# A change to a kernel

A Trainium2 kernel in raw Bass. Each change is traced through the code before it is run; then its result is given, and at the end why.

## The inputs

From the reference program:

~~~python
kernel_name = 'mk_xattn_ffn_d4_seqx_r4_e49ff5'
~~~

The reference program's inputs, by name, type and shape:

~~~text
x: float32 [8, 256, 256]
ctx_2048: float32 [8, 256, 512]
mask_BxS2_if0: int32 [8, 256]
mask_BxS2_fk1: float32 [8, 256]
L0_xattn_W_in: float32 [256, 256]
L0_xattn_b_in: float32 [256]
L0_xattn_g_res: float32 [256]
L0_xattn_g_init: float32 [512]
L0_ffn_g_info: float32 [12, 2, 256]
L0_ffn_W_qkv: float32 [256, 768]
L0_ffn_W_proj: float32 [256, 256]
L0_ffn_b_proj: float32 [256]
L1_xattn_w_qkv: float32 [768, 256]
L1_xattn_w_proj: float32 [256, 256]
L1_xattn_b_proj: float32 [256]
L1_ffn_router_w: float32 [8, 256]
L1_ffn_w1: float32 [256, 3072]
L1_ffn_w2: float32 [3072, 256]
L2_xattn_Wq: float32 [256, 1024]
L2_xattn_Wkv: float32 [512, 2048]
L2_xattn_null_kv: float32 [2, 64]
L2_xattn_Wout: float32 [1024, 256]
L2_xattn_ln_scale: float32 [256]
L2_xattn_ln_bias: float32 [256]
L2_ffn_k0: bool [512, 1024]
L2_ffn_k1: bool [1024, 1024]
L2_ffn_k2: bool [1024, 256]
L2_ffn_s0: float32 []
L2_ffn_s1: float32 []
L2_ffn_s2: float32 []
L3_xattn_W_src: float32 [512, 512]
L3_xattn_b_src: float32 [512]
L3_xattn_W_tgt: float32 [256, 256]
L3_xattn_b_tgt: float32 [256]
L3_xattn_W_out: float32 [256, 512]
L3_xattn_b_out: float32 [256]
L3_ffn_in_proj_w: float32 [768, 256]
L3_ffn_in_proj_b: float32 [768]
L3_ffn_out_proj_w: float32 [256, 256]
L3_ffn_out_proj_b: float32 [256]
L3_ffn_ln1_g: float32 [256]
L3_ffn_ln1_b: float32 [256]
L3_ffn_ln2_g: float32 [256]
L3_ffn_ln2_b: float32 [256]
L3_ffn_wg: float32 [256, 8]
L3_ffn_w1: float32 [8, 256, 1024]
L3_ffn_b1: float32 [8, 1024]
L3_ffn_w2: float32 [8, 1024, 256]
L3_ffn_b2: float32 [8, 256]
~~~

## The kernel

This version passes the check below. Parts that the changes do not touch are left out, as marked.

~~~python
from contextlib import ExitStack
import math
import numpy as np
import concourse.bass as bass
from concourse import mybir
STAGES = 8
F32 = mybir.dt.float32
BF16 = mybir.dt.bfloat16
I32 = mybir.dt.int32
U32 = mybir.dt.uint32
U8 = mybir.dt.uint8
ALU = mybir.AluOpType
# ... lines 13 to 15 left out
B, N, D = 8, 256, 256
T = B * N
P = 128
KD = D // P
# ... lines 20 to 22 left out
KC = DC // P
# ... lines 24 to 60 left out
def build(nc, A, out):
    top = ExitStack()
    with top:
        g = Program()
        g.nc, g.A = nc, A
        def sb(name, shape, dt=F32, ctx=top):
            return ctx.enter_context(nc.sbuf_tensor(name, shape, dt))
# ... lines 68 to 76 left out
        g.sb, g.sem = sb, sem
        g.bank = [top.enter_context(nc.psum_tensor(f"bank{i}", [P, 512], F32)) for i in range(8)]
        g.X = sb("X", [P, KD, T])
        g.XN = sb("XN", [P, KD, T])
# ... lines 81 to 147 left out
def layer_norm_phase(g, tag, src=None, dst=None, gain=None, shift=None, resid=None, rms_gain=None, eps=None,
# ... lines 149 to 155 left out
    S = Program()
    (S.mean_ready, S.centred, S.squared, S.var_ready, S.std_ready, S.rstd_ready, S.spread, S.normed) = (
        g.sem(f"{tag}_{n}") for n in names)
# ... lines 159 to 161 left out
    with nc.Block() as block:
# ... lines 163 to 208 left out
        def _(v):
            with v.Fori(0, NG // 2) as pair:
# ... lines 211 to 233 left out
                for j in range(2):
                    v.wait_ge(S.spread, gi + j + 1)
                    for k in range(KD):
# ... lines 237 to 248 left out
                        else:
                            done = v.scalar_tensor_tensor(g.ln_sq[:, j, k], g.ln_cent[:, j, k], gain[:, k:k + 1],
# ... lines 251 to 260 left out
def depool_layer(g):
    nc, A = g.nc, g.A
    ident, iota, chan = g.c("ident"), g.c("iota"), g.c("chan")
    with ExitStack() as ctx:
        sb = lambda n, s, dt=F32: g.sb("dp_" + n, s, dt, ctx)
        W = sb("W", [P, KD, D])
        bias = sb("bias", [P, KD])
# ... lines 268 to 341 left out
        with nc.Block() as block:
# ... lines 343 to 395 left out
            def _(pe):
                with pe.Fori(0, NG) as gi:
                    pe.wait_ge(us, 5 * gi + 5)
                    for m in range(KD):
# ... lines 400 to 402 left out
                        for bb in range(2):
                            for c in range(2):
                                mm = pe.matmul(g.bank[m][:, bb * N:(bb + 1) * N], u[:, 2 * bb + c, m * P:(m + 1) * P],
                                               gd[:, c, bb * N:(bb + 1) * N], start=False,
# ... lines 407 to 419 stand in the diff
    FILLS = NB
    HF = 256 // dh
    RF = HF // (2 * per)
    FB = heads // HF
    OC = heads * dh // P
# ... lines 425 to 431 stand in the diff
    spreadS = sb("spread", [P, 2, 512])
    outT = sb("outT", [P, OC, N])
    (scored, maxed, exped, turned, copied_v, copied_a, ready, freed_v, freed_a, valued, inverted, widened, scaled) = (
        g.sem(f"{tag}_{n}") for n in ("scored", "maxed", "exped", "turned", "copied_by_vector", "copied_by_scalar",
                                      "shared_ready", "freed_by_vector", "freed_by_scalar", "valued", "inverted",
                                      "widened", "scaled"))
    ld = [g.sem(f"{tag}_loaded{j}") for j in range(2)] if n_loads else None
    S = [g.bank[u] for u in range(4)]
# ... lines 440 to 449 left out
    if reg is not None:
# ... lines 451 to 457 left out
        rout = sb("rout", [P, KD, REG])
# ... lines 459 to 481 stand in the diff
            return front[use[2]][0]
# ... lines 483 to 485 left out
    ready_at, freed_at, counts = {}, {}, {"v": 0, "a": 0}
    for n, use in enumerate(order):
        ready_at[use] = n + 1
        counts[freer(use)] += 1
        freed_at[use] = counts[freer(use)]
    def wait_freed(eng, use):
# ... lines 492 to 500 stand in the diff
    with nc.Block() as block:
# ... lines 502 to 524 left out
        def _(pe):
            pe.wait_ge(wl, 16 * n_weights)
            def scores(n):
                b, r = divmod(n, R)
                if r == 0:
# ... lines 530 to 546 stand in the diff
            def turn(n, f):
                fill = FILLS * n + f
                last = f if NB == 4 else 2 * f + 1
                pe.wait_ge(exped, 4 * n + last + 1)
                if fill >= 2:
                    pe.wait_ge(copied_v if f % 2 == 0 else copied_a, (fill - 2) // 2 + 1)
                for j in range(4):
                    u, blk = (f, j) if NB == 4 else (2 * f + j // 2, j % 2)
# ... lines 555 to 580 stand in the diff
            def shared(use):
# ... lines 582 to 637 left out
                mm.then_inc(ready, 1)
            for use in first:
                shared(use)
# ... lines 641 to 672 stand in the diff
                    return
                bank = shared_bank(use)
                if use[0] == "reg":
                    act.wait_ge(reg_maxed, use[1] + 1)
                    e = act.activation(rp[:], bank[0:RN, 0:N], ACT.Exp, bias=rst[:, 0:1], accum_out=rst[:, 1:2])
                else:
                    act.wait_ge(ready, ready_at[use])
                    if use[0] == "front":
                        e = front[use[2]][2](act, bank, use[1])
                    elif use[0] == "spread":
                        e = act.activation(spreadS[:, use[1] % 2], bank[:], ACT.Copy)
                    else:
                        e = act.activation(pnT[:], bank[0:heads, 0:N], ACT.Copy)
                e.then_inc(freed_a, 1)
            for use in first:
                shared(use)
            for n in range(NR + 3):
# ... lines 690 to 703 stand in the diff
            def maxima(n, u):
                v.wait_ge(scored, 4 * n + u + 1)
                v.tensor_reduce(nmax[:, n % 2, u], S[u][:, 0:W].rearrange("p (h k) -> p h k", h=per),
# ... lines 707 to 713 stand in the diff
                v.reciprocal(inv[:, f % 2], sums[:, f % 2]).then_inc(inverted, 1)
# ... lines 715 to 718 left out
                if null is not None:
                    b, fb = divmod(f, FB)
                    v.wait_ge(inverted, f + 1)
                    v.wait_ge(null_taken, RF * (f + 1))
                    v.tensor_tensor(pn[:, b % 2, :, fb * HF:(fb + 1) * HF].rearrange("p i (r a) -> p i r a", a=2),
                                    pnull[:, f % 2].rearrange("p r i a -> p i r a"),
                                    inv[:, f % 2].rearrange("p i (r a) -> p i r a", a=2), ALU.mult)\
# ... lines 726 to 732 stand in the diff
                if reg is not None:
                    wait_freed(v, ("reg", b, 3))
                    v.wait_ge(scaled, 2 * f + 1)
                    v.tensor_tensor(outT[:, :, 0:REG], outT[:, :, 0:REG], rout[:], ALU.add).then_inc(scaled, 1)
# ... lines 737 to 744 left out
            def shared(use):
                bank = shared_bank(use)
                if use[0] == "reg" and use[2] == 0:
                    v.wait_ge(ready, ready_at[use])
                    v.tensor_reduce(rst[:, 0:1], bank[0:RN, 0:N], AX.X, ALU.max, negate=True).then_inc(reg_maxed, 1)
                if freer(use) != "v":
                    return
                v.wait_ge(ready, ready_at[use])
                if use[0] == "front":
                    e = front[use[2]][2](v, bank, use[1])
                elif use[0] == "project":
                    e = finish(v, bank, use[1])
                elif use[0] == "null_product":
                    e = v.tensor_copy(nvw[:], bank[0:heads, 0:D])
                elif use[2] == 1:
                    e = v.tensor_copy(rpT[:].rearrange("p c n -> p (c n)"), bank[:, 0:2 * RN])
                elif use[2] == 2:
                    e = v.scalar_tensor_tensor(ro[:], bank[0:RN, 0:N], rst[:, 2:3], g.c("regblk")[0:RN, :],
                                               ALU.mult, ALU.mult)
                else:
                    e = v.tensor_copy(rout[:].rearrange("p m r -> p (m r)"), bank[:, 0:KD * REG])
                e.then_inc(freed_v, 1)
                if use[0] == "reg" and use[2] == 1:
                    v.wait_ge(freed_a, freed_at[("reg", use[1], 0)])
                    v.reciprocal(rst[:, 2:3], rst[:, 1:2]).then_inc(reg_inverted, 1)
                    v.wait_ge(reg_inverted, use[1] + 1)
            for use in first:
# ... lines 772 to 786 stand in the diff
                    scale((n - 2) // RF)
def register_attention_layer(g):
    nc, A = g.nc, g.A
    with ExitStack() as ctx:
        sb = lambda n, s, dt=F32: g.sb("ra_" + n, s, dt, ctx)
        Wqkv = sb("Wqkv", [P, KD, 3 * D])
        Wp = sb("Wp", [P, KD, D])
        bias = sb("bias", [P, KD])
        wl, wp = g.sem("rs_weights"), g.sem("ra_weights")
# ... lines 796 to 918 left out
        qz = sb("qz", [P, 2, 2, KD, N])
        kk = sb("k", [P, 2, KD, N])
        vz = sb("vz", [P, 2, 2, 2 * D])
        vv = sb("v", [P, 2, 2, D])
        rmask = sb("rmask", [2, 16 * REG], BF16)
        made, cleared = g.sem("ra_made"), g.sem("ra_cleared")
        with nc.Block() as block:
# ... lines 926 to 929 left out
                v.memset(rmask[0:1], 0.0).then_inc(made, 1)
# ... lines 931 to 938 stand in the diff
        def k_of(h, i, b):
            s = 32 * ((h % 8) // 2)
            return kk[s:s + 32, b % 2, h // 8, :]
        def mask(i, b, hs):
            r = 32 * ((hs[0] % 8) // 2)
# ... lines 944 to 951 stand in the diff
        for m in range(KD):
            for k in range(chunks):
                mm = pe.matmul(bank[:, m * N:(m + 1) * N], W[:, k, m * P:(m + 1) * P], outT[:, k],
                               start=(k == 0), stop=(k == chunks - 1 and extra is None))
            if extra is not None:
                mm = pe.matmul(bank[:, m * N:(m + 1) * N], extra[0][:, m * P:(m + 1) * P], extra[1][:],
                               start=False, stop=True)
        return mm
    return product
def add_to_stream(g, bias):
    def finish(v, bank, b):
        for m in range(KD):
            x = g.X[:, m, b * N:(b + 1) * N]
            f = v.scalar_tensor_tensor(x, bank[:, m * N:(m + 1) * N], bias[:, m:m + 1], x, ALU.add, ALU.add)
# ... lines 966 to 1000 stand in the diff
    nc, A = g.nc, g.A
    with ExitStack() as ctx:
        sb = lambda n, s, dt=F32: g.sb("ca_" + n, s, dt, ctx)
        Wqkv = sb("Wqkv", [P, KD, 3 * D])
        Wp = sb("Wp", [P, KD, D])
        bias = sb("bias", [P, KD])
        qz = sb("qz", [P, 2, 2, KD, N])
        kk = sb("k", [P, 2, KD, 2 * N])
        vv = sb("v", [P, 2, 4, 2 * D])
        wl, zeroed = g.sem("ca_weights"), g.sem("ca_zeroed")
# ... lines 1011 to 1014 left out
        def prepare(po):
            for j in range(2):
                po.memset(vv[:, j, 2:4], 0.0).then_inc(zeroed, 1)
            po.wait_ge(zeroed, 2)
        layer_norm_phase(g, "n1x", prefetch=prefetch, prepare=prepare)
        def load(sp, b):
            yield sp.dma_start(kk[:, b % 2, :, 0:N], feature_rows(A["ctx"][0:D, b * N:(b + 1) * N]))
# ... lines 1022 to 1038 stand in the diff
    nc, A = g.nc, g.A
    E, WIDTHS = 8, [256] * 4 + [512] * 4
# ... lines 1041 to 1046 left out
        sb = lambda n, s, dt=F32: g.sb("rf_" + n, s, dt, ctx)
# ... lines 1048 to 1062 left out
        hh = sb("hh", [P, 3, GT])
        wl, xc, rp, ee, rv, cp, cc, hp, ra, rcd, hd, y, done = (g.sem("rf_" + n) for n in (
            "weights", "group_copied", "logits", "exp", "route_step", "spread", "spread_copied", "hidden", "relu",
            "weighted", "squared", "output", "group_done"))
# ... lines 1067 to 1180 left out
def null_attention_layer(g):
    nc, A = g.nc, g.A
    H, DH = 16, 64
    INNER = H * DH
    IC = INNER // P
    with ExitStack() as outer:
        gain = g.sb("na_gain", [P, KD], F32, outer)
        shift = g.sb("na_shift", [P, KD], F32, outer)
        with ExitStack() as ctx:
            sb = lambda n, s, dt=F32: g.sb("na_" + n, s, dt, ctx)
            Wq = sb("Wq", [P, KD, INNER])
            Wkv = sb("Wkv", [P, KC, 2 * INNER])
            Wo = sb("Wo", [P, IC, D])
            cxT = sb("cxT", [P, 2, KC, N])
# ... lines 1195 to 1209 left out
            def prepare(po):
                po.wait_ge(nkl, 32)
                for j in range(2):
                    po.tensor_copy(kk[:, j, :, N], nk[:]).then_inc(placed, 1)
                po.wait_ge(placed, 2)
            layer_norm_phase(g, "n2x", prefetch=prefetch, prepare=prepare)
# ... lines 1216 to 1236 stand in the diff
                    def v_product(pe, bank, b, t=t, half=half):
                        for k in range(KC):
                            mm = pe.matmul(bank[:], cxT[:, b % 2, k, t * P:(t + 1) * P],
                                           Wkv[:, k, INNER + half * 512:INNER + (half + 1) * 512],
                                           start=(k == 0), stop=(k == KC - 1))
                        return mm
                    def v_take(eng, bank, b, t=t, half=half):
# ... lines 1244 to 1253 stand in the diff
                             lambda h: ((h % 4) // 2, (h % 2) * DH, DH, True, True),
                             project(Wo, IC), finish, wl, 6, load=load, n_loads=1, load_after=load_after,
                             null={"values": nv, "out": Wo})
# ... lines 1257 to 1270 left out
        sb = lambda n, s, dt=F32: g.sb("sf_" + n, s, dt, ctx)
# ... lines 1272 to 1306 left out
        xc, st, sp0, hp, ha, s1, hs, y, done = (g.sem("sf_" + n) for n in (
            "group_copied", "x_split", "x_parts", "hidden", "relu", "h_split", "h_parts", "output", "group_done"))
# ... lines 1309 to 1369 left out
def masked_attention_layer(g):
    nc, A = g.nc, g.A
    H, DH = 8, 32
    with ExitStack() as ctx:
        sb = lambda n, s, dt=F32: g.sb("ma_" + n, s, dt, ctx)
        Ws = sb("Ws", [P, KC, 2 * D])
        Wt = sb("Wt", [P, KD, D])
        Wo = sb("Wo", [P, 2 * KD, D])
        bs = sb("bs", [P, 4])
        bt = sb("bt", [P, KD])
        bo = sb("bo", [P, KD])
        bv = sb("bv", [1, D])
        mrow = sb("mrow", [P, T])
        mrows = sb("mrows", [P, T])
        mcol = sb("mcol", [P, T // P])
        drop = sb("drop", [P, T], BF16)
        cxT = sb("cxT", [P, 2, KC, N])
        qq = sb("q", [P, 2, KD, N])
        kk = sb("k", [P, 2, KD, N])
        vv = sb("v", [P, 3, 2, D])
        wl, ml, st = g.sem("ma_weights"), g.sem("mk_loaded"), g.sem("mk_step")
        def prefetch(sp):
# ... lines 1392 to 1399 left out
            sp.dma_start(bv[:], A["L3_xattn_b_src"][D:2 * D].unsqueeze(0)).then_inc(wl, 16)
        def prepare(po):
            po.wait_ge(ml, 32)
            po.tensor_scalar(drop[:], mrow[:], 0.0, -BIG, ALU.is_equal, ALU.mult).then_inc(st, 1)
            po.tensor_scalar(mrows[:], mrow[:], DH ** -0.5, None, ALU.mult).then_inc(st, 1)
            po.wait_ge(st, 2)
# ... lines 1406 to 1442 stand in the diff
        def product(pe, bank, outT, b, extra):
            for m in range(KD):
                for k in range(2 * KD):
                    mm = pe.matmul(bank[:, m * N:(m + 1) * N], Wo[:, k, m * P:(m + 1) * P],
# ... lines 1447 to 1453 stand in the diff
                         lambda h: (h // 4, (h % 4) * DH, DH, True, True),
                         product, add_to_stream(g, bo), wl, 7, mask=mask, load=load, n_loads=1, load_after=load_after)
def position_attention_layer(g):
    nc, A = g.nc, g.A
    H, DH, NP = 4, 64, 16
    with ExitStack() as outer:
# ... lines 1460 to 1462 left out
        with ExitStack() as ctx:
            sb = lambda n, s, dt=F32: g.sb("pa_" + n, s, dt, ctx)
            W = sb("W", [P, KD, 3 * D])
            Wo = sb("Wo", [P, KD, D])
            bi = sb("bi", [P, 6])
            bo = sb("bo", [P, KD])
            bv = sb("bv", [1, D])
# ... lines 1470 to 1483 left out
            def prepare(po):
                for half in range(2):
                    r = 64 * half
                    po.tensor_copy(pq[r:r + NP], g.c("posq")[0:NP, :]).then_inc(made, 1)
                    for c in range(2):
# ... lines 1489 to 1517 stand in the diff
            def finish(v, bank, b):
                for m in range(KD):
                    for i in range(2):
                        c0 = m * N + i * P
                        o = Y[:, m].rearrange("p (l n) -> p l n", l=B)[:, :, (2 * b + i) * NP:(2 * b + i + 1) * NP]
                        f = v.scalar_tensor_tensor(o, bank[:, c0:c0 + P].rearrange("p (l n) -> p l n", l=B),
                                                   bo[:, m:m + 1], g.XN[:, m, b * N + i * P:b * N + (i + 1) * P]
                                                   .rearrange("p (l n) -> p l n", l=B), ALU.add, ALU.add)
# ... lines 1526 to 1532 stand in the diff
                             lambda h: (h // 2, (h % 2) * DH, DH, True, True),
# ... lines 1534 to 1820 left out
~~~

## The check

Each version is built for the chip and then run in the instruction-level simulator with its race detector on. The run must end, and the outputs must be finite and agree with the reference within bounds. A version can fail by a data race, a semaphore race, a deadlock, NaN or inf, wrong values, a read of memory that it has not written, or a refusal by the build. The simulator fills memory that was never written with NaN and refuses most reads of bytes that still belong to an earlier tile.

## Change 1, to the kernel above

~~~diff
--- before.py
+++ after.py
@@ -407,13 +407,15 @@
                                                stop=(c == 1 and bb == 1), skip_group_check=True)
                     mm.then_inc(mm2, 1)
                     pe.wait_ge(done, gi + 1)
-def attention_stream(g, ctx, tag, heads, dh, rounds, keys, front, q_of, k_of, v_of, slot_of, project, finish, wl,
-                     n_weights, mask=None, own_keys=False, load=None, n_loads=0, load_after=None, null=None, reg=None):
+def attention_stream(g, ctx, tag, heads, dh, groups, keys, front, front_at, q_of, k_of, v_of, slot_of, project, finish,
+                     wl, n_weights, mask=None, own_keys=False, load=None, n_loads=0, load_after=None, null=None, reg=None):
     nc = g.nc
     ident = g.c("ident")
-    R = len(rounds)
+    GA = len(groups[0])
+    VR = 2 if GA == 4 else 1
+    R = VR * len(groups)
     NR = B * R
-    per = len(rounds[0][0])
+    per = len(groups[0][0])
     W = per * keys
     KC = 1 if own_keys else keys // P
     NB = per * KC
@@ -425,7 +427,7 @@
     sb = lambda n, s, dt=F32: g.sb(f"{tag}_{n}", s, dt, ctx)
     nmax = sb("nmax", [P, 2, 4, per])
     prob = sb("prob", [P, 2, 4, W])
-    pT = sb("pT", [P, 2, 2 * NB, 2, P])
+    pT = sb("pT", [P, 2, GA * NB, 2, P])
     sums = sb("sums", [P, 2, 2, HF])
     inv = sb("inv", [P, 2, 2, HF])
     wide = sb("wide", [P, 2, 2, HF, dh])
@@ -459,23 +461,28 @@
         reg_made, reg_maxed, reg_inverted = (g.sem(f"{tag}_{n}") for n in ("reg_queries", "reg_maxed", "reg_inverted"))
     def local(h):
         return h % HF
+    def unit(n, u):
+        r = n % R
+        return (r % 2, u, groups[r // 2][u]) if GA == 4 else (u // 2, u % 2, groups[r][u % 2])
+    def values_due(n):
+        return 2 <= n <= NR + 1 and (n - 2) % VR == VR - 1
     first = [("null_product",)] if null is not None else []
     first += [("front", 0, k) for k in range(len(front))]
     slots = []
     for n in range(NR + 3):
         b, r = divmod(n, R)
         uses = []
+        if 2 <= n < NR + 2 and (n - 2) % RF == RF - 1:
+            uses.append(("spread", (n - 2) // RF))
         if n >= R + 2 and (n - R - 2) % R == 0:
             uses.append(("project", (n - R - 2) // R))
-        if n >= 2 and n < NR + 2 and (n - 2) % RF == RF - 1:
-            uses.append(("spread", (n - 2) // RF))
         if null is not None and n >= R + 1 and (n - R - 1) % R == 0:
             uses.append(("null", (n - R - 1) // R))
         if reg is not None and n < NR:
             uses.append(("reg", b, r))
         if b + 1 < B:
-            uses += [("front", b + 1, k) for k in range(len(front)) if k * R // len(front) == r]
-        slots.append([uses[p::FILLS + 1] for p in range(FILLS + 1)])
+            uses += [("front", b + 1, k) for k in range(len(front)) if front_at[k] == r]
+        slots.append([uses[2::3], uses[0::3], uses[1::3]])
     order = first + [use for iteration in slots for slot in iteration for use in slot]
     def freer(use):
         if use[0] == "front":
@@ -492,9 +499,9 @@
         eng.wait_ge(freed_v if freer(use) == "v" else freed_a, freed_at[use])
     def wait_front(eng, b):
         for who in "va":
-            last = [("front", b, k) for k in range(len(front)) if front[k][0] == who]
-            if last:
-                wait_freed(eng, last[-1])
+            taken = [("front", b, k) for k in range(len(front)) if front[k][0] == who]
+            if taken:
+                wait_freed(eng, max(taken, key=lambda use: freed_at[use]))
     def shared_bank(use):
         n = ready_at[use] - 1
         return g.bank[n % 4] if n < len(first) else M
@@ -530,17 +537,18 @@
                     wait_front(pe, b)
                     if n_loads:
                         pe.wait_ge(ld[b % 2], 16 * n_loads * (b // 2 + 1))
-                for i in range(2):
-                    for a in range(2):
+                for u0 in range(0, 4, GA):
+                    for u in range(u0, u0 + GA):
+                        i, a, hs = unit(n, u)
                         if n > 0:
-                            pe.wait_ge(exped, 4 * (n - 1) + 2 * i + a + 1)
+                            pe.wait_ge(exped, 4 * (n - 1) + u + 1)
                         if mask is not None:
-                            ml, mr = mask(i, b, rounds[r][a])
-                            pe.matmul(S[2 * i + a][:, 0:W], ml, mr, start=True, stop=False, skip_group_check=True)
+                            ml, mr = mask(i, b, hs)
+                            pe.matmul(S[u][:, 0:W], ml, mr, start=True, stop=False, skip_group_check=True)
                     for hh in range(per):
-                        for a in range(2):
-                            h = rounds[r][a][hh]
-                            mm = pe.matmul(S[2 * i + a][:, hh * keys:(hh + 1) * keys], q_of(h, i, b), k_of(h, i, b),
+                        for u in range(u0, u0 + GA):
+                            i, a, hs = unit(n, u)
+                            mm = pe.matmul(S[u][:, hh * keys:(hh + 1) * keys], q_of(hs[hh], i, b), k_of(hs[hh], i, b),
                                            start=(mask is None), stop=(hh == per - 1), skip_group_check=True)
                             if hh == per - 1:
                                 mm.then_inc(scored, 1)
@@ -555,26 +563,26 @@
                     c0 = (blk // KC) * keys + (blk % KC) * P
                     mm = pe.transpose(TB[f % 2][:, j * P:(j + 1) * P], prob[:, n % 2, u, c0:c0 + P], ident)
                 mm.then_inc(turned, 1)
-            def values(n):
-                b, r = divmod(n, R)
-                f, r2 = divmod(n, RF)
-                fills = FILLS * n + FILLS
+            def values(w):
+                b, r = divmod(VR * w, R)
+                f = VR * w // RF
+                fills = FILLS * VR * (w + 1)
                 pe.wait_ge(copied_v, fills // 2)
                 pe.wait_ge(copied_a, fills // 2)
-                if r2 == 0 and f > 0:
+                if VR * w % RF == 0 and f > 0:
                     pe.wait_ge(scaled, f if reg is None else 2 * (f - 1) + 1)
                 for hh in range(per):
                     for c in range(2 if own_keys else KC):
-                        for a in range(2):
-                            h = rounds[r][a][hh]
+                        for a in range(GA):
+                            h = groups[r // VR][a][hh]
                             m, s, rows, begins, ends = slot_of(h)
                             if own_keys:
                                 o = O[s:s + rows, m * N + c * P:m * N + (c + 1) * P]
-                                p = pT[:, n % 2, a * NB + hh, c]
+                                p = pT[:, w % 2, a * NB + hh, c]
                                 begin = end = True
                             else:
                                 o = O[s:s + rows, m * N:(m + 1) * N]
-                                p = pT[:, n % 2, a * NB + hh * KC + c].rearrange("p i q -> p (i q)")
+                                p = pT[:, w % 2, a * NB + hh * KC + c].rearrange("p i q -> p (i q)")
                                 begin, end = begins and c == 0, ends and c == KC - 1
                             mm = pe.matmul(o, v_of(h, c, b), p, start=begin, stop=end, skip_group_check=True)
                 mm.then_inc(valued, 1)
@@ -641,32 +649,48 @@
             for n in range(NR + 3):
                 if n < NR:
                     scores(n)
-                for p in range(FILLS + 1):
-                    for use in slots[n][p]:
+                for use in slots[n][0]:
+                    shared(use)
+                if 1 <= n <= NR:
+                    turn(n - 1, 0)
+                    turn(n - 1, 1)
+                if FILLS == 4:
+                    if values_due(n):
+                        values((n - 2) // VR)
+                    else:
+                        for use in slots[n][1]:
+                            shared(use)
+                    if 1 <= n <= NR:
+                        turn(n - 1, 2)
+                        turn(n - 1, 3)
+                    if values_due(n):
+                        for use in slots[n][1]:
+                            shared(use)
+                else:
+                    for use in slots[n][1]:
                         shared(use)
-                    if p < FILLS and 1 <= n <= NR:
-                        turn(n - 1, p)
-                if 2 <= n <= NR + 1:
-                    values(n - 2)
+                    if values_due(n):
+                        values((n - 2) // VR)
+                for use in slots[n][2]:
+                    shared(use)
         @block.scalar
         def _(act):
             act.wait_ge(wl, 16 * n_weights)
             def exps(n, u):
-                b, r = divmod(n, R)
-                i, a = divmod(u, 2)
+                i, a, hs = unit(n, u)
                 f = n // RF
                 act.wait_ge(maxed, 4 * n + u + 1)
                 if null is not None and n >= 2:
                     act.wait_ge(null_taken, n - 1)
                 for hh in range(per):
-                    hl = local(rounds[r][a][hh])
+                    hl = local(hs[hh])
                     e = act.activation(prob[:, n % 2, u, hh * keys:(hh + 1) * keys],
                                        S[u][:, hh * keys:(hh + 1) * keys], ACT.Exp, bias=nmax[:, n % 2, u, hh:hh + 1],
                                        accum_out=sums[:, f % 2, i, hl:hl + 1])
                 e.then_inc(exped, 1)
             def copy_turned(n, f):
                 act.wait_ge(turned, FILLS * n + f + 1)
-                o = pT[:, n % 2, (f % 2) * NB:(f % 2 + 1) * NB, f // 2] if NB == 4 else pT[:, n % 2, :, f]
+                o = pT[:, n // 2 % 2, 4 * f:4 * f + 4, n % 2] if GA == 4 else pT[:, n % 2, :, f]
                 act.activation(o, TB[f % 2][:].rearrange("p (j q) -> p j q", j=4), ACT.Copy).then_inc(copied_a, 1)
             def shared(use):
                 if freer(use) != "a":
@@ -690,14 +714,32 @@
                 if n < NR:
                     exps(n, 0)
                     exps(n, 1)
-                for p in range(FILLS + 1):
-                    for use in slots[n][p]:
+                for use in slots[n][0]:
+                    shared(use)
+                if FILLS == 4:
+                    if 1 <= n <= NR:
+                        copy_turned(n - 1, 1)
+                    if n < NR:
+                        exps(n, 2)
+                        exps(n, 3)
+                    if not values_due(n):
+                        for use in slots[n][1]:
+                            shared(use)
+                    if 1 <= n <= NR:
+                        copy_turned(n - 1, 3)
+                    if values_due(n):
+                        for use in slots[n][1]:
+                            shared(use)
+                else:
+                    if n < NR:
+                        exps(n, 2)
+                        exps(n, 3)
+                    if 1 <= n <= NR:
+                        copy_turned(n - 1, 1)
+                    for use in slots[n][1]:
                         shared(use)
-                    if p % 2 == 0 and p < FILLS and n < NR:
-                        for u in ((2 + p // 2,) if FILLS == 4 else (2, 3)):
-                            exps(n, u)
-                    if p % 2 == 1 and 1 <= n <= NR:
-                        copy_turned(n - 1, p)
+                for use in slots[n][2]:
+                    shared(use)
         @block.vector
         def _(v):
             v.wait_ge(wl, 16 * n_weights)
@@ -707,7 +749,7 @@
                                 AX.X, ALU.max, negate=True).then_inc(maxed, 1)
             def copy_turned(n, f):
                 v.wait_ge(turned, FILLS * n + f + 1)
-                o = pT[:, n % 2, (f % 2) * NB:(f % 2 + 1) * NB, f // 2] if NB == 4 else pT[:, n % 2, :, f]
+                o = pT[:, n // 2 % 2, 4 * f:4 * f + 4, n % 2] if GA == 4 else pT[:, n % 2, :, f]
                 v.tensor_copy(o, TB[f % 2][:].rearrange("p (j q) -> p j q", j=4)).then_inc(copied_v, 1)
             def invert(f):
                 v.wait_ge(exped, 4 * RF * (f + 1))
@@ -726,7 +768,7 @@
                      .then_inc(null_scaled, 1)
             def scale(f):
                 b, fb = divmod(f, FB)
-                v.wait_ge(valued, RF * (f + 1))
+                v.wait_ge(valued, RF // VR * (f + 1))
                 wait_freed(v, ("spread", f))
                 v.tensor_tensor(outT[:, 2 * fb:2 * fb + 2].rearrange("p m q -> p (m q)"), O[:], spreadS[:, f % 2],
                                 ALU.mult).then_inc(scaled, 1)
@@ -772,15 +814,31 @@
                 shared(use)
             for n in range(NR + 3):
                 if n < NR:
-                    for u in range(4):
+                    for u in range(2 if FILLS == 4 else 4):
                         maxima(n, u)
                     if reg is not None and n % R == 0:
                         reg_queries(n // R)
-                for p in range(FILLS + 1):
-                    for use in slots[n][p]:
+                for use in slots[n][0]:
+                    shared(use)
+                if 1 <= n <= NR:
+                    copy_turned(n - 1, 0)
+                if FILLS == 4:
+                    if n < NR:
+                        maxima(n, 2)
+                        maxima(n, 3)
+                    if not values_due(n):
+                        for use in slots[n][1]:
+                            shared(use)
+                    if 1 <= n <= NR:
+                        copy_turned(n - 1, 2)
+                    if values_due(n):
+                        for use in slots[n][1]:
+                            shared(use)
+                else:
+                    for use in slots[n][1]:
                         shared(use)
-                    if p % 2 == 0 and p < FILLS and 1 <= n <= NR:
-                        copy_turned(n - 1, p)
+                for use in slots[n][2]:
+                    shared(use)
                 if 1 <= n <= NR and (n - 1) % RF == RF - 1:
                     invert((n - 1) // RF)
                 if 2 <= n <= NR + 1 and (n - 2) % RF == RF - 1:
@@ -931,8 +989,8 @@
             @block.gpsimd
             def _(po):
                 po.memset(vz[:], 0.0).then_inc(cleared, 1)
-        front = qkv_front(g, Wqkv, qz, g.c("even16"), lambda b: kk[:, b % 2], lambda b, t: vz[:, b % 2, t],
-                          lambda b, t: vv[:, b % 2, t])
+        front = qkv_front(g, Wqkv, qz, g.c("even16"), lambda b: kk[:, b % 2], lambda b: vz[:, b % 2],
+                          lambda b: vv[:, b % 2])
         def q_of(h, i, b):
             s = 32 * ((h % 8) // 2)
             return qz[s:s + 32, b % 2, h % 2, h // 8, i * P:(i + 1) * P]
@@ -944,8 +1002,8 @@
             return qm[r:r + 2, b * N + i * P:b * N + (i + 1) * P], km[r:r + 2, b].rearrange("c r n -> c (r n)")
         reg = {"q_mask": rmask[:], "k_mask": lambda b: km[0:2, b, 0], "k": lambda k, b: kk[:, b % 2, k],
                "v": lambda c, b: vv[:, b % 2, c], "q": lambda s, b: qz[:, b % 2, s, :, 0:REG]}
-        attention_stream(g, ctx, "ra", 16, 16, [[[4 * r, 4 * r + 1], [4 * r + 2, 4 * r + 3]] for r in range(4)], N,
-                         front, q_of, k_of, lambda h, c, b: vz[:, b % 2, c, 32 * h:32 * h + 32], pair_slot,
+        groups = [[[8 * m + 2 * a, 8 * m + 2 * a + 1] for a in range(4)] for m in range(2)]
+        attention_stream(g, ctx, "ra", 16, 16, groups, N, front, (0, 2, 3), q_of, k_of, lambda h, c, b: vz[:, b % 2, c, 32 * h:32 * h + 32], pair_slot,
                          project(Wp, KD), add_to_stream(g, bias), wp, 2, mask=mask, reg=reg)
 def project(W, chunks):
     def product(pe, bank, outT, b, extra):
@@ -966,35 +1024,35 @@
         return f
     return finish
 def qkv_front(g, Wqkv, qz, even, keys_of, values_of, plain_values_of=None):
-    front = []
-    for m in range(2 * KD):
-        def product(pe, bank, b, m=m):
+    def two_chunks(first):
+        def product(pe, bank, b):
+            for m in range(KD):
+                for k in range(KD):
+                    mm = pe.matmul(bank[:, m * N:(m + 1) * N], Wqkv[:, k, (first + m) * P:(first + m + 1) * P],
+                                   g.XN[:, k, b * N:(b + 1) * N], start=(k == 0), stop=(k == KD - 1))
+            return mm
+        return product
+    def take_queries(v, bank, b):
+        for s in range(2):
+            o = v.tensor_scalar(qz[:, b % 2, s].rearrange("p m n -> p (m n)"), bank[:], even[:, s:s + 1], None, ALU.mult)
+        return o
+    def take_keys(act, bank, b):
+        return act.activation(keys_of(b), bank[:].rearrange("p (m n) -> p m n", m=KD), ACT.Copy)
+    def value_product(pe, bank, b):
+        for t in range(2):
             for k in range(KD):
-                mm = pe.matmul(bank[:, 0:N], Wqkv[:, k, m * P:(m + 1) * P], g.XN[:, k, b * N:(b + 1) * N],
-                               start=(k == 0), stop=(k == KD - 1))
-            return mm
-        def take(eng, bank, b, m=m):
-            if m < KD:
-                for s in range(2):
-                    o = eng.tensor_scalar(qz[:, b % 2, s, m], bank[:, 0:N], even[:, s:s + 1], None, ALU.mult)
-                return o
-            return eng.activation(keys_of(b)[:, m - KD], bank[:, 0:N], ACT.Copy)
-        front.append(("v" if m < KD else "a", product, take, False))
-    for t in range(2):
-        def product(pe, bank, b, t=t):
-            for k in range(KD):
-                mm = pe.matmul(bank[:, 0:D], g.XN[:, k, b * N + t * P:b * N + (t + 1) * P], Wqkv[:, k, 2 * D:3 * D],
-                               start=(k == 0), stop=(k == KD - 1))
-            return mm
-        def take(eng, bank, b, t=t):
-            pairs = values_of(b, t).rearrange("p (a x) -> p a x", x=64)
-            of = bank[:, 0:D].rearrange("p (a x) -> p a x", x=32)
-            if plain_values_of is not None:
-                eng.tensor_copy(plain_values_of(b, t), bank[:, 0:D])
-            eng.tensor_copy(pairs[:, :, 0:16], of[:, :, 0:16])
-            return eng.tensor_copy(pairs[:, :, 48:64], of[:, :, 16:32])
-        front.append(("v", product, take, False))
-    return front
+                mm = pe.matmul(bank[:, t * D:(t + 1) * D], g.XN[:, k, b * N + t * P:b * N + (t + 1) * P],
+                               Wqkv[:, k, 2 * D:3 * D], start=(k == 0), stop=(k == KD - 1))
+        return mm
+    def take_values(v, bank, b):
+        pairs = values_of(b).rearrange("p t (a x) -> p (t a) x", x=64)
+        of = bank[:].rearrange("p (a x) -> p a x", x=32)
+        if plain_values_of is not None:
+            v.tensor_copy(plain_values_of(b), bank[:].rearrange("p (t d) -> p t d", t=2))
+        v.tensor_copy(pairs[:, :, 0:16], of[:, :, 0:16])
+        return v.tensor_copy(pairs[:, :, 48:64], of[:, :, 16:32])
+    return [("v", two_chunks(0), take_queries, False), ("a", two_chunks(KD), take_keys, False),
+            ("v", value_product, take_values, False)]
 def pair_slot(h):
     return h // 8, 32 * ((h % 8) // 2), 32, h % 2 == 0, h % 2 == 1
 def context_attention_layer(g):
@@ -1022,17 +1080,16 @@
             yield sp.dma_start(vv[:, b % 2, 0:2],
                                A["ctx_values"][b * N:(b + 1) * N, :].rearrange("(t p) d -> p t d", p=P))
         def load_after(sp, b, ready, ready_at, valued, R):
-            sp.wait_ge(valued, R * (b + 1))
-        front = qkv_front(g, Wqkv, qz, g.c("even16"), lambda b: kk[:, b % 2, :, N:2 * N], lambda b, t: vv[:, b % 2, 2 + t])
+            sp.wait_ge(valued, R // 2 * (b + 1))
+        front = qkv_front(g, Wqkv, qz, g.c("even16"), lambda b: kk[:, b % 2, :, N:2 * N], lambda b: vv[:, b % 2, 2:4])
         def q_of(h, i, b):
             s = 32 * ((h % 8) // 2)
             return qz[s:s + 32, b % 2, h % 2, h // 8, i * P:(i + 1) * P]
         def k_of(h, i, b):
             s = 32 * ((h % 8) // 2)
             return kk[s:s + 32, b % 2, h // 8, :]
-        rounds = [[[8 * m + 4 * half + odd], [8 * m + 4 * half + 2 + odd]]
-                  for m in range(2) for odd in range(2) for half in range(2)]
-        attention_stream(g, ctx, "ca", 16, 16, rounds, 2 * N, front, q_of, k_of,
+        groups = [[[8 * m + 2 * a + odd] for a in range(4)] for m in range(2) for odd in range(2)]
+        attention_stream(g, ctx, "ca", 16, 16, groups, 2 * N, front, (0, 4, 6), q_of, k_of,
                          lambda h, c, b: vv[:, b % 2, c, 32 * h:32 * h + 32], pair_slot,
                          project(Wp, KD), add_to_stream(g, bias), wl, 3, load=load, n_loads=2, load_after=load_after)
 def routed_ffn_layer(g):
@@ -1216,21 +1273,25 @@
             def load(sp, b):
                 yield sp.dma_start(cxT[:, b % 2], feature_rows(A["ctx"][:, b * N:(b + 1) * N]))
             front = []
-            for m in range(IC):
-                def q_product(pe, bank, b, m=m):
-                    for k in range(KD):
-                        mm = pe.matmul(bank[:, 0:N], Wq[:, k, m * P:(m + 1) * P], g.XN[:, k, b * N:(b + 1) * N],
-                                       start=(k == 0), stop=(k == KD - 1))
+            for m0 in range(0, IC, 2):
+                def q_product(pe, bank, b, m0=m0):
+                    for m in range(2):
+                        for k in range(KD):
+                            mm = pe.matmul(bank[:, m * N:(m + 1) * N], Wq[:, k, (m0 + m) * P:(m0 + m + 1) * P],
+                                           g.XN[:, k, b * N:(b + 1) * N], start=(k == 0), stop=(k == KD - 1))
                     return mm
-                def q_take(eng, bank, b, m=m):
-                    return eng.tensor_scalar(qq[:, b % 2, m], bank[:, 0:N], DH ** -0.5, None, ALU.mult)
-                def k_product(pe, bank, b, m=m):
-                    for k in range(KC):
-                        mm = pe.matmul(bank[:, 0:N], Wkv[:, k, m * P:(m + 1) * P], cxT[:, b % 2, k],
-                                       start=(k == 0), stop=(k == KC - 1))
+                def q_take(eng, bank, b, m0=m0):
+                    return eng.tensor_scalar(qq[:, b % 2, m0:m0 + 2].rearrange("p m n -> p (m n)"), bank[:], DH ** -0.5,
+                                             None, ALU.mult)
+                def k_product(pe, bank, b, m0=m0):
+                    for m in range(2):
+                        for k in range(KC):
+                            mm = pe.matmul(bank[:, m * N:(m + 1) * N], Wkv[:, k, (m0 + m) * P:(m0 + m + 1) * P],
+                                           cxT[:, b % 2, k], start=(k == 0), stop=(k == KC - 1))
                     return mm
-                def k_take(eng, bank, b, m=m):
-                    return eng.activation(kk[:, b % 2, m, 0:N], bank[:, 0:N], ACT.Copy)
+                def k_take(eng, bank, b, m0=m0):
+                    return eng.activation(kk[:, b % 2, m0:m0 + 2, 0:N], bank[:].rearrange("p (m n) -> p m n", m=2),
+                                          ACT.Copy)
                 front += [("v", q_product, q_take, False), ("a", k_product, k_take, True)]
             for t in range(2):
                 for half in range(2):
@@ -1244,10 +1305,11 @@
                         return eng.tensor_copy(vv[:, b % 2, t, half * 512:(half + 1) * 512], bank[:])
                     front.append(("v", v_product, v_take, True))
             def load_after(sp, b, ready, ready_at, valued, R):
-                sp.wait_ge(ready, ready_at[("front", b, len(front) - 1)])
+                sp.wait_ge(ready, max(ready_at[("front", b, k)] for k in range(len(front))))
             def finish(v, bank, b):
                 return v.tensor_copy(g.XN[:, :, b * N:(b + 1) * N], bank[:].rearrange("p (m n) -> p m n", m=KD))
             attention_stream(g, ctx, "na", H, DH, [[[2 * r], [2 * r + 1]] for r in range(H // 2)], N + 1, front,
+                             [k * 8 // 12 for k in range(12)],
                              lambda h, i, b: qq[(h % 2) * DH:(h % 2 + 1) * DH, b % 2, h // 2, i * P:(i + 1) * P],
                              lambda h, i, b: kk[(h % 2) * DH:(h % 2 + 1) * DH, b % 2, h // 2, :],
                              lambda h, c, b: vv[:, b % 2, c, h * DH:(h + 1) * DH],
@@ -1406,37 +1468,43 @@
         layer_norm_phase(g, "n3x", prefetch=prefetch, prepare=prepare)
         def load(sp, b):
             yield sp.dma_start(cxT[:, b % 2], feature_rows(A["ctx"][:, b * N:(b + 1) * N]))
-        front = []
-        for m in range(KD):
-            def q_product(pe, bank, b, m=m):
+        def q_product(pe, bank, b):
+            for m in range(KD):
                 for k in range(KD):
-                    mm = pe.matmul(bank[:, 0:N], Wt[:, k, m * P:(m + 1) * P], g.XN[:, k, b * N:(b + 1) * N],
-                                   start=(k == 0), stop=(k == KD - 1))
-                return mm
-            def q_take(eng, bank, b, m=m):
-                return eng.scalar_tensor_tensor(qq[:, b % 2, m], bank[:, 0:N], bt[:, m:m + 1],
-                                                mrows[:, b * N:(b + 1) * N], ALU.add, ALU.mult)
-            def k_product(pe, bank, b, m=m):
+                    mm = pe.matmul(bank[:, m * N:(m + 1) * N], Wt[:, k, m * P:(m + 1) * P],
+                                   g.XN[:, k, b * N:(b + 1) * N], start=(k == 0), stop=(k == KD - 1))
+            return mm
+        def q_take(v, bank, b):
+            for m in range(KD):
+                o = v.scalar_tensor_tensor(qq[:, b % 2, m], bank[:, m * N:(m + 1) * N], bt[:, m:m + 1],
+                                           mrows[:, b * N:(b + 1) * N], ALU.add, ALU.mult)
+            return o
+        def k_product(pe, bank, b):
+            for m in range(KD):
                 for k in range(KC):
-                    mm = pe.matmul(bank[:, 0:N], Ws[:, k, m * P:(m + 1) * P], cxT[:, b % 2, k],
+                    mm = pe.matmul(bank[:, m * N:(m + 1) * N], Ws[:, k, m * P:(m + 1) * P], cxT[:, b % 2, k],
                                    start=(k == 0), stop=(k == KC - 1))
-                return mm
-            def k_take(eng, bank, b, m=m):
-                return eng.scalar_tensor_tensor(kk[:, b % 2, m], bank[:, 0:N], bs[:, m:m + 1],
-                                                mrow[:, b * N:(b + 1) * N], ALU.add, ALU.mult)
-            front += [("v", q_product, q_take, False), ("v", k_product, k_take, True)]
-        for t in range(2):
-            def v_product(pe, bank, b, t=t):
-                pe.matmul(bank[:, 0:D], g.c("ones")[0:1, :], bv[:], start=True, stop=False)
+            return mm
+        def k_take(v, bank, b):
+            for m in range(KD):
+                o = v.scalar_tensor_tensor(kk[:, b % 2, m], bank[:, m * N:(m + 1) * N], bs[:, m:m + 1],
+                                           mrow[:, b * N:(b + 1) * N], ALU.add, ALU.mult)
+            return o
+        def v_product(pe, bank, b):
+            for t in range(2):
+                pe.matmul(bank[:, t * D:(t + 1) * D], g.c("ones")[0:1, :], bv[:], start=True, stop=False)
                 for k in range(KC):
-                    mm = pe.matmul(bank[:, 0:D], cxT[:, b % 2, k, t * P:(t + 1) * P], Ws[:, k, D:2 * D],
+                    mm = pe.matmul(bank[:, t * D:(t + 1) * D], cxT[:, b % 2, k, t * P:(t + 1) * P], Ws[:, k, D:2 * D],
                                    start=False, stop=(k == KC - 1))
-                return mm
-            def v_take(eng, bank, b, t=t):
-                return eng.activation(vv[:, b % 3, t], bank[:, 0:D], ACT.Copy, scale=mcol[:, 2 * b + t:2 * b + t + 1])
-            front.append(("a", v_product, v_take, True))
+            return mm
+        def v_take(act, bank, b):
+            for t in range(2):
+                o = act.activation(vv[:, b % 3, t], bank[:, t * D:(t + 1) * D], ACT.Copy,
+                                   scale=mcol[:, 2 * b + t:2 * b + t + 1])
+            return o
+        front = [("v", q_product, q_take, False), ("v", k_product, k_take, True), ("a", v_product, v_take, True)]
         def load_after(sp, b, ready, ready_at, valued, R):
-            sp.wait_ge(ready, ready_at[("front", b, len(front) - 1)])
+            sp.wait_ge(ready, max(ready_at[("front", b, k)] for k in range(len(front))))
         def mask(i, b, hs):
             r = 32 * (hs[0] % 4)
             return g.onesb[r:r + 1, :], drop[r:r + 1, b * N:(b + 1) * N].unsqueeze(1).to_broadcast([1, 2, N])
@@ -1447,7 +1515,7 @@
                                    g.XN[:, k, b * N:(b + 1) * N] if k < KD else outT[:, k - KD],
                                    start=(k == 0), stop=(k == 2 * KD - 1))
             return mm
-        attention_stream(g, ctx, "ma", H, DH, [[[0, 4], [1, 5]], [[2, 6], [3, 7]]], N, front,
+        attention_stream(g, ctx, "ma", H, DH, [[[h, h + 4] for h in range(4)]], N, front, (0, 0, 1),
                          lambda h, i, b: qq[(h % 4) * DH:(h % 4 + 1) * DH, b % 2, h // 4, i * P:(i + 1) * P],
                          lambda h, i, b: kk[(h % 4) * DH:(h % 4 + 1) * DH, b % 2, h // 4, :],
                          lambda h, c, b: vv[:, b % 3, c, h * DH:(h + 1) * DH],
@@ -1489,29 +1557,35 @@
                         po.tensor_copy(pk[r:r + NP, c], g.c("posk")[0:NP, :]).then_inc(made, 1)
                 po.wait_ge(made, 6)
             layer_norm_phase(g, "n3f", prefetch=prefetch, prepare=prepare, by_position=True)
-            front = []
-            for m in range(2 * KD):
-                def product(pe, bank, b, m=m):
+            def two_chunks(first):
+                def product(pe, bank, b):
+                    for m in range(KD):
+                        for k in range(KD):
+                            mm = pe.matmul(bank[:, m * N:(m + 1) * N], W[:, k, (first + m) * P:(first + m + 1) * P],
+                                           g.XN[:, k, b * N:(b + 1) * N], start=(k == 0), stop=(k == KD - 1))
+                    return mm
+                return product
+            def take_queries(v, bank, b):
+                for m in range(KD):
+                    o = v.tensor_scalar(qq[:, b % 2, m], bank[:, m * N:(m + 1) * N], bi[:, m:m + 1], DH ** -0.5,
+                                        ALU.add, ALU.mult)
+                return o
+            def take_keys(act, bank, b):
+                for m in range(KD):
+                    o = act.activation(kk[:, b % 2, m], bank[:, m * N:(m + 1) * N], ACT.Identity,
+                                       bias=bi[:, KD + m:KD + m + 1])
+                return o
+            def v_product(pe, bank, b):
+                for t in range(2):
+                    pe.matmul(bank[:, t * D:(t + 1) * D], g.c("ones")[0:1, :], bv[:], start=True, stop=False)
                     for k in range(KD):
-                        mm = pe.matmul(bank[:, 0:N], W[:, k, m * P:(m + 1) * P], g.XN[:, k, b * N:(b + 1) * N],
-                                       start=(k == 0), stop=(k == KD - 1))
-                    return mm
-                def take(eng, bank, b, m=m):
-                    if m < KD:
-                        return eng.tensor_scalar(qq[:, b % 2, m], bank[:, 0:N], bi[:, m:m + 1], DH ** -0.5,
-                                                 ALU.add, ALU.mult)
-                    return eng.activation(kk[:, b % 2, m - KD], bank[:, 0:N], ACT.Identity, bias=bi[:, m:m + 1])
-                front.append(("v" if m < KD else "a", product, take, False))
-            for t in range(2):
-                def v_product(pe, bank, b, t=t):
-                    pe.matmul(bank[:, 0:D], g.c("ones")[0:1, :], bv[:], start=True, stop=False)
-                    for k in range(KD):
-                        mm = pe.matmul(bank[:, 0:D], g.XN[:, k, b * N + t * P:b * N + (t + 1) * P], W[:, k, 2 * D:3 * D],
-                                       start=False, stop=(k == KD - 1))
-                    return mm
-                def v_take(eng, bank, b, t=t):
-                    return eng.tensor_copy(vv[:, b % 4, t], bank[:, 0:D])
-                front.append(("v", v_product, v_take, False))
+                        mm = pe.matmul(bank[:, t * D:(t + 1) * D], g.XN[:, k, b * N + t * P:b * N + (t + 1) * P],
+                                       W[:, k, 2 * D:3 * D], start=False, stop=(k == KD - 1))
+                return mm
+            def v_take(v, bank, b):
+                return v.tensor_copy(vv[:, b % 4].rearrange("p t d -> p (t d)"), bank[:])
+            front = [("v", two_chunks(0), take_queries, False), ("a", two_chunks(KD), take_keys, False),
+                     ("v", v_product, v_take, False)]
             def mask(i, b, hs):
                 r = 64 * (hs[0] % 2)
                 return pq[r:r + NP, :], pk[r:r + NP].rearrange("c r n -> c (r n)")
@@ -1526,7 +1600,7 @@
                 return f
             def rows(h):
                 return slice((h % 2) * DH, (h % 2 + 1) * DH)
-            attention_stream(g, ctx, "pa", H, DH, [[[0, 2], [1, 3]]], P, front,
+            attention_stream(g, ctx, "pa", H, DH, [[[0, 2], [1, 3]]], P, front, (0, 0, 0),
                              lambda h, i, b: qq[rows(h), b % 2, h // 2, i * P:(i + 1) * P],
                              lambda h, i, b: kk[rows(h), b % 2, h // 2, i * P:(i + 1) * P],
                              lambda h, c, b: vv[:, b % 4, c, h * DH:(h + 1) * DH],
~~~

### Trace

1. Hunks in order.
- `attention_stream`: `rounds` becomes `groups` plus `front_at`; `GA`, `VR`, `R`.
- `pT` is `[P, 2, GA*NB, 2, P]`.
- `unit`, `values_due`; spread goes ahead of project; slots are `[uses[2::3], uses[0::3], uses[1::3]]`.
- `wait_front` takes the largest `freed_at`.
- `scores` walks units; `values(w)` covers `VR` rounds.
- PE, scalar and vector loops are rewritten for `FILLS == 4` and 2; `copy_turned` target and the `valued` count in `scale` change.
- Fronts of ra/ca, na, ma, pa fill whole 512-column banks; `load_after` changes in ca, na, ma.

2. Constants per layer.
- ra: per 2, NB 4, GA 4, R 4, RF 4.
- ca: per 1, keys 512, NB 4, GA 4, R 8, RF 8.
- ma: one group of four pairs, NB 4, GA 4, R 2, RF 2.
- na: GA 2, VR 1, R 8, NB 2, RF 2.
- pa: GA 2, R 1, NB 2, RF 1.

So `FILLS == 4` coincides with `GA == 4`. With GA 4, round r does query half r % 2 of `groups[r // 2]`; over RF rounds every `sums[:, f % 2, i, hl]` is written once. ra: r=0,1 cover heads 0–7, r=2,3 heads 8–15.

3. Does `pT` line up? The copy of turn (n, f) goes to `pT[:, n // 2 % 2, 4*f:4*f+4, n % 2]`, with f the unit a. `values(w)` reads `pT[:, w % 2, a*NB + hh*KC + c]` over both halves, and w = n // 2. Its waits are 8(w+1)//2 = 4(w+1) on each of `copied_v` and `copied_a`, which get two per round: after round 2w+1 each is 4w+4. At VR 1 with FILLS 2 the wait is w+1, one copy per engine per round. Overwrite: values(w) is issued in iteration 2w+3, the copies for round 2w+4 wait on turns issued in iteration 2w+5. The Trainium skill says matmuls complete in program order, so `turned` covers the earlier reads. The layout and the reuse agree.

4. First and last trips of `values_due` with VR 2: n=3 gives w=0; NR is even, so n=NR+1 gives w=NR/2−1, the last. `scale(f)` waits RF//2·(f+1): 2, 4 and 1 per f for ra, ca and ma, equal to the values calls per f. The O guard `VR * w % RF == 0` fires once per f and waits for the previous scale, issued by vector in an earlier iteration. For ra it is 2(f−1)+1, the increment after the read of O.

5. Can the scores race on a bank? All four units first wait for `exped` of 4(n−1)+u+1; `scored` increments come in u order at the last hh. In ra, ca and ma unit u takes rows 32u for queries, and in ra and ma for the mask too (`(h % 8) // 2` or `h % 4`), and bank `S[u]`. Hence each bank sees one row tile. In O, ra starts even heads on quadrant a, then accumulates c=1 and the odd heads; ca's odd group follows with `begins` false. For ma the hh=0 heads finish before hh=1 starts in the other half's columns. A start clears bits of a finished group only, not its data, as the skill's PSUM page states.

6. Do the engines agree on shared order? Order is slot 0, 1, 2. PE: slot 0, turns 0 and 1, then either slot 1 and turns 2, 3, or values, turns 2, 3, slot 1; then slot 2. Vector and scalar place copies 2 and 3 after slot 1 when not due and before it when due, matching. Turn 2 needs vector's copy 0, which precedes slot 1; turn 3 needs scalar's copy 1, likewise. Scores(n+1) needs exps(n, 3), which needs maxima(n, 3), behind only slot 0 and copy 0 on vector and slot 0 and copy 1 on scalar. For FILLS 2, turns 0 and 1 need copies of the previous round only. No cycle appears.

7. Project at R(b+1)+2 needs the last scale of b, at the end of vector iteration R(b+1)+1, which needs values and spread of that iteration on PE. ra n=6: slots are [f1], [project], [reg2]; n=6 is not due, and nothing in vector's n=5 waits on PE's n=6.

8. Spread now precedes project: in pa, R = RF = 1, iteration b+3 holds spread(b+1) then project(b). `scale(b+1)` overwrites `outT` at the end of that vector iteration and its spread wait no longer implies that project(b) read it. Does anything else? Vector runs `for use in slots[n][2]: shared(use)` first, and project's `finish` follows `v.wait_ge(ready, ready_at[use])`. That closes it. In the other layers project falls in an earlier iteration than the next batch's first scale. `spreadS` slot f+2 waits on an invert that vector issues after scale(f), as far as the printed lines go.

9. Fronts out of k order: na at n=10 has uses [project, f3, f4], so f4 comes first. `wait_front` and both `load_after` lines take maxima, so they follow the true last. na has 12 fronts and 12 entries `k * 8 // 12`; the others have three. A first list of three uses banks 0–2, and round 0 waits for both freers. The M-bank wait of lines 582–637 is left out.

10. Buffer reuse by fronts. ra values enter `vz` at r=3; batch b−1's last values are issued at Rb+1. ca: r=6 against Rb+1. ma: `vv` has three slots. pa has four. `qz`, `kk`: the last scores are at Rb−1. ca's DMA reload waits 4(b+1) `valued`, four per batch. `prob` for round n is written after scalar waited on the last turn of n−2 in iteration n−1.

11. Shapes. `take_values`: `vz[:, b % 2]` gives 16 pairs of 64, strides merge (8·64 = 512); the bank gives 16 of 32. Plain values are [P, 2, 256]. `take_keys` targets [P, 2, 256] in ra and ca. na's key target is [P, 2, 256] in rows of 257. pa's bias is `KD + m`, the earlier columns. Each changed front product completes one 256-column group before the next start, 512 fp32 in one bank. `pT` grows 16 KiB; the visible ca tensors come to about 98 KiB beside 32 KiB for X and XN, the full total cannot be formed.

12. The riskiest new access is pa's `outT` write after the spread/project swap, closed by the `ready` wait in vector's slot 2. No fault was found; the forecast is a pass, with residual risk in the unprinted M-bank waits and the space total.

Verdict before the run: it passes the check (chance of passing: 86 in 100).

### Result

The version passed the check. It also gave the right result on a Trainium2 chip.

## Why change 1 passed

A near version failed with a data race:

~~~text
RaceCondition: Single-core race (core 0)
WRITE(pa_q) without proper synchronization with prior op READ(pa_q) which is PE instruction #8443, but this WRITE is only synchronized with PE instructions through #8440.
Prior Instruction I-19003 :  PE Matmult out=[dt.float32@bank0_set:[[512, 128], [1, 128]]] in=[dt.float32@pa_k_set+512:[[1024, 64], [1, 128]], dt.float32@pa_q_set+512:[[1024, 64], [1, 128]]] start_tensor_calc=False stop_tensor_calc=False tile_size=(64, 128) tile_position=(0, 0) 
[cut]
~~~

From that version to this one:

~~~diff
--- before.py
+++ after.py
@@ -500,7 +500,7 @@
     def wait_front(eng, b):
         for who in "va":
-            last = [("front", b, k) for k in range(len(front)) if front[k][0] == who]
-            if last:
-                wait_freed(eng, last[-1])
+            taken = [("front", b, k) for k in range(len(front)) if front[k][0] == who]
+            if taken:
+                wait_freed(eng, max(taken, key=lambda use: freed_at[use]))
     def shared_bank(use):
         n = ready_at[use] - 1
@@ -1306,5 +1306,5 @@
                     front.append(("v", v_product, v_take, True))
             def load_after(sp, b, ready, ready_at, valued, R):
-                sp.wait_ge(ready, ready_at[("front", b, len(front) - 1)])
+                sp.wait_ge(ready, max(ready_at[("front", b, k)] for k in range(len(front))))
             def finish(v, bank, b):
                 return v.tensor_copy(g.XN[:, :, b * N:(b + 1) * N], bank[:].rearrange("p (m n) -> p m n", m=KD))
@@ -1505,5 +1505,5 @@
         front = [("v", q_product, q_take, False), ("v", k_product, k_take, True), ("a", v_product, v_take, True)]
         def load_after(sp, b, ready, ready_at, valued, R):
-            sp.wait_ge(ready, ready_at[("front", b, len(front) - 1)])
+            sp.wait_ge(ready, max(ready_at[("front", b, k)] for k in range(len(front))))
         def mask(i, b, hs):
             r = 32 * (hs[0] % 4)
~~~

The riskiest place is the order in which a batch's fronts are taken. `slots.append([uses[2::3], uses[0::3], uses[1::3]])` can put front 0 after front 2.

In pa, R is 1 and `front_at` is (0, 0, 0). At n = 2 the uses are spread, f0, f1, f2, so the slots are [f1], [spread, f2], [f0]. Queries (f0, vector) are taken last, after values (f2, vector).

The near version waited for `last[-1]`, which is k = 2, a smaller `freed_v` count than f0's. Scores could then read `pa_q` before `take_queries` wrote it. `max(taken, key=lambda use: freed_at[use])` waits for f0's count.

The message fits, though it does not name the iteration. The read at `pa_q_set+512` is buffer 1, batch 3, whose fronts come at n = 2. The write is ordered only through #8440, likely the last query product; two mask matmuls would follow, and #8443 is then the first score. It is reported as a write after a read because the read ran ahead.

At n = 0 and 1 f0 is followed by f1, whose product likely waits for the single bank M (that wait is not printed). From n = 3 f2 follows f0. The deciding rule, that a write by one engine must be synchronized with another engine's earlier read of the same buffer, comes from the message; the counts come from the code.

The trace in hindsight. The forecast was right. Step 9 decided it: it saw fronts out of k order and closed that with the maxima in `wait_front`. Its example, na at n = 10, is out of order but harmless there, since f11 is na's last vector front either way. The case that fails, pa at n = 2, was not traced, and step 12 ranked pa's `outT` as riskiest instead.

False: step 6, "behind only slot 0 and copy 0 on vector"; in ra, when n % R is 0, `reg_queries(n // R)` also precedes `maxima(n, 3)`.

The pass settles the unformed space total for the build, and, for the simulated run, the M-bank waits in left-out lines on which steps 9 and 12 rested. The separate chip run gave right values.

To carry over. When a change reorders uses that share a counting semaphore, check that each wait for a set targets its largest count, and list the order for every iteration whose set of uses differs, the start of the pipeline included.
